# State-space scan, windowed attention and routed expert layers over eight sequences

A Trainium2 kernel in raw Bass, and a series of changes to it. Each change is traced through the code, then its result is given.

The kernel runs eight sequences through a state-space block (`Ssm`), a windowed attention block (`Att`) and two routed expert passes per sequence in the order of `ORDER`. Each engine's queue is built from a main loop over expert chunks, `chunk(c)`, with generator streams placed between chunks by the slot each one yields. The tensor queue fills the gate and up banks `pg` and `pu`, the scalar and vector queues turn them into `h_b`, and the down products land in `pd`, which `weigh` adds to the residual `xb`. The smaller products share one bank, `side_ps`, and attention shares two, `att_ps`; `Banks` numbers the turns in the order of the tensor queue and guards each with a full and a free semaphore. All other order between engines and DMAs comes from explicit semaphore counts.

## The inputs

The reference program's inputs, by name, type and shape:

~~~text
L0_attn_a_x: float32 [8, 512, 128]
L0_attn_a_W_in: float32 [128, 128]
L0_attn_a_Kx: float32 [64, 1, 3]
L0_attn_a_Kz: float32 [64, 1, 3]
L0_attn_a_W_xproj: float32 [24, 64]
L0_attn_a_W_dt: float32 [64, 8]
L0_attn_a_b_dt: float32 [64]
L0_attn_a_A_log: float32 [64, 8]
L0_attn_a_D: float32 [64]
L0_attn_a_W_out: float32 [128, 128]
L0_attn_b_Wq: float32 [128, 128]
L0_attn_b_bq: float32 [128]
L0_attn_b_Wk: float32 [128, 128]
L0_attn_b_bk: float32 [128]
L0_attn_b_Wv: float32 [128, 128]
L0_attn_b_bv: float32 [128]
L0_attn_b_Wo: float32 [128, 128]
L0_attn_b_bo: float32 [128]
L0_ffn_w_router: float32 [128, 8]
L0_ffn_w_gating: float32 [128, 8]
L0_ffn_w_gate: float32 [8, 128, 512]
L0_ffn_w_up: float32 [8, 128, 512]
L0_ffn_w_down: float32 [8, 512, 128]
~~~

## The kernel

This version passes the check below. Parts that the changes do not touch are left out, as marked.

~~~python
import contextlib
import numpy as np
import concourse.bass as bass
from concourse import mybir
from concourse.alu_op_type import AluOpType as ALU
F32 = mybir.dt.float32
F32R = mybir.dt.float32r
ACT = mybir.ActivationFunctionType
AX = mybir.AxisListType.X
B, L, D = 8, 512, 128
P = 128
TT = L // P
INNER, DSTATE, DTRANK = 64, 8, 8
KT = INNER * DSTATE // P
HEADS, HD = 16, 8
CHUNK, LEFT = 10, 25
QT = 100
NQT = -(-L // QT)
KW = QT + LEFT + 1
E, F = 8, 512
NCH = E * F // P
CPE = F // P
LAG = 4
EPS = 1e-5
NEG = -1e30
ORDER = [(0, 1), (1, 1), (2, 1)] + [p for b in range(3, B) for p in ((b - 3, 2), (b, 1))] + [(b, 2) for b in (5, 6, 7)]
MAIN_OF = {p: m for m, p in enumerate(ORDER)}
NM = len(ORDER)
NC = NCH * NM
SETUP = 40
NXB = 4
NH = 8
T_HEAD = [-9, 25] + [NCH * m - 8 for m in range(2, NM)]
T_END = [NCH * (m + 1) + LAG + 1.5 for m in range(NM)]
def _ssm_slots(i):
    if i == 0:
        return dict(ln=-33, win=-31, dt=-26, k=(-24, -21.5, -19, -16.5), y=-10.5)
    if i == 1:
        return dict(ln=1.5, win=3.5, dt=6, k=(9, 12, 15, 18), y=23.5)
    if i == 2:
        return dict(ln=30, win=32.5, dt=36, k=(40, 43, 46, 49), y=54.5)
    o = NCH * (2 * i - 4)
    return dict(ln=o - 8, win=o - 5, dt=o + 1, k=(o + 7, o + 13, o + 26, o + 32), y=o + 42)
T_SSM = [_ssm_slots(i) for i in range(B)]
T_ATT = [38 + 55 * b for b in range(B)]
ATT_PACE = [2.6] + [3.0] * (B - 2) + [2.5]
_COLS = {}
def _layout():
    at = 0
    for name, n in (("w_bc", 16), ("w_dtx", 128), ("w_dt", 128), ("w_q", 128), ("w_k", 128), ("w_v", 128),
                    ("w_in", 128), ("k_conv", 3),
                    ("b_dt", 1), ("a_log", KT), ("d_skip", 1), ("w_out_y", 128), ("w_out_z", 128),
                    ("w_route", 2 * E), ("b_q", 1), ("b_k", 1),
                    ("b_v", 1), ("w_o", 128), ("b_o", 128), ("ident", 128),
                    ("mask", KW), ("lo_ssm", 1), ("bc_sign", 1)):
        _COLS[name] = (at, n)
        at += n
    return at
NPACK = _layout()
NRAW = _COLS["w_in"][0]
def build(nc, x_d, pack_d, wg_d, wu_d, wd_d, out_d):
    ctx = contextlib.ExitStack()
    with ctx:
        def sb(name, shape, dt=F32):
            return ctx.enter_context(nc.sbuf_tensor(name, shape, dt))
        def sem(name):
            s = ctx.enter_context(nc.semaphore(name))
            sems.append(s)
            return s
        sems = []
        pack = sb("pack", [P, NPACK - NRAW])
        def pk(name):
            at, n = _COLS[name]
            return pack[:, at - NRAW:at - NRAW + n] if at >= NRAW else raw[:, at:at + n]
# ... lines 75 to 84 left out
        xb = [sb(f"x{i}", [P, TT, D]) for i in range(NXB)]
        xn_ffn = sb("ffn_rows", [P, TT, D])
        fx = [sb(f"ffn_x{s}", [P, L]) for s in range(2)]
        fxh = [sb(f"ffn_x_hi{s}", [P, L], F32R) for s in range(2)]
        fxl = [sb(f"ffn_x_lo{s}", [P, L], F32R) for s in range(2)]
        h_b = sb("h", [P, NH, L])
        u_b = sb("staged", [P, 3, L])
        ln_buf = {k: (sb(f"bn6_{k}", [P, TT, 6]), sb(f"mv_{k}", [P, TT, 2]), sb(f"rstd_{k}", [P, TT]))
                  for k in ("ssm_ln", "att_ln", "ffn_ln")}
        lg = sb("route", [P, TT, 2, E])
        lmax = sb("route_max", [P, TT, 2])
        mix = [sb(f"mix{s}", [P, TT, E]) for s in range(2)]
        cws = sb("mix_sums", [P, TT, 4])
        arena = sb("arena", [P, 10, L])
        xb2, zb, delta, tot, cv, sxT = (arena[:, i, :] for i in range(6))
        btile, ctile = ([arena[:, i + s, :] for s in range(2)] for i in (6, 8))
        bc_t = sb("bc_rows", [2 * DSTATE, L])
        bc_d = [nc.dram_tensor(f"bc_spread{s}", (2 * DSTATE, L), F32, kind="Internal").ap() for s in range(2)]
        x_raw = arena[:, 3, :].rearrange("p (t d) -> p t d", t=TT)
        dec = arena[:, 4:6, :]
        xn_ssm = arena[:, 0, :].rearrange("p (t d) -> p t d", t=TT)
        raw = u_b[:, 1:3, :].rearrange("p a b -> p (a b)")[:, 0:NRAW]
        xs = sb("xs_lo", [P, L], F32R)[:, :]
        xsm = arena[:, 2, :].bitcast(F32R)
        NU = 8 * KW
        N_V, N_S = NQT * HEADS * 40, max(2 * NU, 4 * L)
        with contextlib.ExitStack() as shared:
            qk_s = shared.enter_context(nc.sbuf_tensor("qk_parts", [P, 2, 2, L], F32R))
# ... lines 113 to 128 left out
        XW = L + 2
        with contextlib.ExitStack() as shared:
            ax = shared.enter_context(nc.sbuf_tensor("attn_x", [P, 2, XW], F32R))
# ... lines 132 to 136 left out
        pg = [ctx.enter_context(nc.psum_tensor(f"pg{i}", [P, L], F32)) for i in range(2)]
        pu = [ctx.enter_context(nc.psum_tensor(f"pu{i}", [P, L], F32)) for i in range(2)]
        pd = ctx.enter_context(nc.psum_tensor("pd", [P, L], F32))
        att_ps = [ctx.enter_context(nc.psum_tensor(f"att_ps{i}", [P, L], F32)) for i in range(2)]
        side_ps = [ctx.enter_context(nc.psum_tensor("side_ps", [P, L], F32))]
        packed, raw_loaded, stored = sem("packed"), sem("raw_loaded"), sem("stored")
        res_loaded = [sem(f"res_loaded{i}") for i in range(NXB)]
        w_loaded, wd_loaded = [sem(f"w_loaded{i}") for i in range(NH)], sem("wd_loaded")
        w_hi, w_lo, w_small, w_prep, wdt_full = sem("w_hi"), [sem("w_lo0"), sem("w_lo1")], sem("w_small"), sem("w_prep"), sem("wdt_full")
        pads_set, bias_full = sem("pads_set"), sem("bias_full")
        raw_packed, sel_set, bc_full = sem("raw_packed"), sem("sel_set"), sem("bc_full")
        g_full, u_full, gate_done, h_done = sem("g_full"), sem("u_full"), sem("gate_done"), sem("h_done")
        down_done, summed = sem("down_done"), sem("summed")
        att_full, att_free = ([sem(f"att_{v}{i}") for i in range(2)] for v in ("full", "free"))
        side_full, side_free = [sem("side_full")], [sem("side_free")]
        ln_sems = {k: (sem(f"{k}_stats"), sem(f"{k}_rstd"), sem(f"{k}_rows")) for k in ("ssm_ln", "att_ln", "ffn_ln")}
        fx_hi, fx_f32, route_exp, mix_ready = sem("fx_hi"), sem("fx_f32"), sem("route_exp"), sem("mix_ready")
        bc_out = sem("bc_out")
        silu_x, xs_m, xs_done = sem("silu_x"), sem("xs_m"), sem("xs_done")
        dt_soft, delta_done = sem("dt_soft"), sem("delta_done")
        bx_done, dec_exp, scan_done = sem("bx_done"), sem("dec_exp"), sem("scan_done")
        dec_clip = sem("dec_clip")
        y_part, y_done, b_moved, c_moved = sem("y_part"), sem("y_done"), [sem("b_moved0"), sem("b_moved1")], [sem("c_moved0"), sem("c_moved1")]
        x_hi, qk_hi, qk_moved = sem("x_hi"), sem("qk_hi"), sem("qk_moved")
        att_done = sem("att_done")
        s_max, s_sub, s_exp, x2_bias = sem("s_max"), sem("s_sub"), sem("s_exp"), sem("x2_bias")
        act_step, dve_step, pool_step = sem("act_step"), sem("dve_step"), sem("pool_step")
        class Chain:
            def __init__(self, eng, s):
                self.eng, self.s, self.n = eng, s, 0
            def count(self, ins):
                self.n += 1
                ins.then_inc(self.s, 1)
            def wait(self):
                self.eng.wait_ge(self.s, self.n)
            def __call__(self, ins):
                self.count(ins)
                self.wait()
        class Banks:
            def __init__(self, ps, full, free):
                self.banks, self.full, self.freed, self.n = ps, full, free, {}
            def at(self, name):
                u, n = self.n[name], len(self.banks)
                return u % n, u // n + 1
            def take(self, pe, name):
                u = self.n[name] = len(self.n)
                i, turn = self.at(name)
                if turn > 1:
                    pe.wait_ge(self.freed[i], turn - 1)
                return self.banks[i]
            def ps(self, name):
                return self.banks[self.at(name)[0]]
            def fill(self, ins, name):
                ins.then_inc(self.full[self.at(name)[0]], 1)
            def wait(self, eng, name):
                i, turn = self.at(name)
                eng.wait_ge(self.full[i], turn)
            def free(self, ins, name):
                ins.then_inc(self.freed[self.at(name)[0]], 1)
            def wait_free(self, eng, name):
                i, turn = self.at(name)
                eng.wait_ge(self.freed[i], turn)
        ab = Banks(att_ps, att_full, att_free)
        b = Banks(side_ps, side_full, side_free)
        def split3(out, w, x_parts, first=True, last=True):
            nc.tensor.matmul(out, w[0], x_parts[0], start=first, stop=False)
            nc.tensor.matmul(out, w[0], x_parts[1], start=False, stop=False)
            return nc.tensor.matmul(out, w[1], x_parts[0], start=False, stop=last)
        def tok(rows_d, i):
            return rows_d[i].rearrange("(t p) d -> p t d", p=P)
        def rows(x):
            return x[:, :, :].rearrange("p t d -> p (t d)")
# ... lines 209 to 222 left out
        def norm_pool(pool, link, kind, k):
            stats, rstd_done, _ = ln_sems[kind]
            _, mv, rstd = ln_buf[kind]
            pool.wait_ge(stats, TT * (k + 1))
            link(nc.gpsimd.tensor_scalar(rstd[:, :], mv[:, :, 1], EPS, None, ALU.add))
            nc.gpsimd.tensor_tensor(rstd[:, :], rstd[:, :], half[:, :], ALU.pow).then_inc(rstd_done, 1)
        def norm_pe(pe, b, kind, k, name, xn):
            ps = b.take(pe, name)
            pe.wait_ge(ln_sems[kind][2], TT * (k + 1))
            for t in range(TT):
                last = nc.tensor.transpose(ps[:, t * P:(t + 1) * P], xn[:, t, :], ident)
            b.fill(last, name)
        class Head:
            @staticmethod
            def pe(pe, link, m):
                t0, slot = T_HEAD[m], m % 2
                yield t0 + 2.5
                norm_pe(pe, b, "ffn_ln", m, ("ln2", m), xn_ffn)
                yield t0 + 4.5
                name = ("route", m)
                ps = b.take(pe, name)
                pe.wait_ge(fx_f32, m + 1)
                for t in range(TT):
                    last = nc.tensor.matmul(ps[:, t * 2 * E:(t + 1) * 2 * E], fx[slot][:, t * P:(t + 1) * P],
                                            pk("w_route"), start=True, stop=True)
                b.fill(last, name)
            @staticmethod
            def act(act, link, m):
                t0, slot = T_HEAD[m], m % 2
                yield t0 + 3
                b.wait(act, ("ln2", m))
                ps = b.ps(("ln2", m))
                nc.scalar.copy(fx[slot][:, :], ps[:, :]).then_inc(fx_f32, 1)
                nc.scalar.copy(fxh[slot][:, :], ps[:, :]).then_inc(fx_hi, 1)
                yield t0 + 6
                b.wait_free(act, ("route", m))
                nc.scalar.activation(lg[:, :, 0, :], lg[:, :, 0, :], ACT.Exp).then_inc(route_exp, 1)
                nc.scalar.activation(lg[:, :, 1, :], lg[:, :, 1, :], ACT.Exp, scale=10.0).then_inc(route_exp, 1)
            @staticmethod
            def dve(dve, link, m):
# ... lines 263 to 280 left out
                link.count(nc.vector.reduce_sum(cws[:, :, 0:2], lg[:, :, :, :], AX))
                link(nc.vector.tensor_tensor(cw[:, :, :], lg[:, :, 0, :], lg[:, :, 1, :], ALU.mult))
                link.count(nc.vector.tensor_tensor(cws[:, :, 2], cws[:, :, 0], cws[:, :, 1], ALU.mult))
                link(nc.vector.reduce_sum(cws[:, :, 3], cw[:, :, :], AX))
                link(nc.vector.scalar_tensor_tensor(cws[:, :, 2], cws[:, :, 2], 1e-9, cws[:, :, 3], ALU.mult, ALU.add))
                link(nc.vector.reciprocal(cws[:, :, 2], cws[:, :, 2]))
                nc.vector.tensor_tensor(cw[:, :, :], cw[:, :, :], cws[:, :, 2].unsqueeze(2).broadcast_to([P, TT, E]),
                                        ALU.mult).then_inc(mix_ready, 1)
            @staticmethod
            def pool(pool, link, m):
                yield T_HEAD[m]
                norm_pool(pool, link, "ffn_ln", m)
        class Ssm:
            @staticmethod
            def pe(pe, link, i):
# ... lines 296 to 304 left out
                    pe.wait_ge(w_small, 1)
                pe.wait_ge(xs_done, i + 1)
                ps = b.take(pe, ("dt", i))
                for v in range(2):
                    last = nc.tensor.matmul(ps[:, :], wdt[v][:, :], xs, start=v == 0, stop=v == 1)
                b.fill(last, ("dt", i))
                ps = b.take(pe, ("bc", i))
                for v in range(2):
                    last = nc.tensor.matmul(ps[0:2 * DSTATE, :], wbc[v][:, :], xs, start=v == 0, stop=v == 1)
                b.fill(last, ("bc", i))
                if i == 0:
                    for k in range(KT):
                        yield at["k"][k] - 0.5
# ... lines 318 to 327 left out
                for t in range(TT):
                    nc.tensor.matmul(ps[:, t * P:(t + 1) * P], zb[0:INNER, t * P:(t + 1) * P],
                                     pk("w_out_z")[0:INNER, :], start=t == 0, stop=False)
                pe.wait_ge(y_done, KT * (i + 1))
                for t in range(TT):
                    last = nc.tensor.matmul(ps[:, t * P:(t + 1) * P], tot[:, t * P:(t + 1) * P], pk("w_out_y"),
# ... lines 334 to 336 left out
            def act(act, link, i):
# ... lines 338 to 341 left out
                yield at["win"] + 2
                b.wait_free(act, ("win", i))
                nc.scalar.activation(xb2[0:INNER, :], cv[0:INNER, :], ACT.Silu).then_inc(silu_x, 1)
                nc.scalar.activation(xb2[INNER:P, :], cv[0:INNER, :], ACT.Silu).then_inc(silu_x, 1)
                nc.scalar.activation(zb[0:INNER, :], cv[INNER:P, :], ACT.Silu).then_inc(silu_x, 1)
                act.wait_ge(silu_x, 3 * i + 2)
                nc.scalar.activation(xsm, xb2, ACT.Copy, scale=pk("lo_ssm")).then_inc(xs_m, 1)
                yield at["dt"] + 0.5
                b.wait_free(act, ("dt", i))
                link.count(nc.scalar.activation(delta, delta, ACT.Exp))
                b.wait(act, ("bc", i))
                b.free(nc.scalar.activation(bc_t[:, :], b.ps(("bc", i))[0:2 * DSTATE, :], ACT.Tanh,
                                            scale=pk("bc_sign")[0:2 * DSTATE, :]), ("bc", i))
                link.wait()
                nc.scalar.activation(delta, delta, ACT.Ln, bias=1.0).then_inc(dt_soft, 1)
                for k in range(KT):
                    yield at["k"][k] + 0.5
                    if k == 0:
                        act.wait_ge(delta_done, i + 1)
                    if k >= 2:
                        act.wait_ge(y_part, KT * i + k - 1)
                    nc.scalar.activation(dec[:, k % 2, :], delta, ACT.Exp, scale=neg_a[:, k:k + 1]).then_inc(dec_exp, 1)
                    if i == 0:
                        act.wait_ge(bc_full, 2 * k + 1)
                        if k >= 2:
                            act.wait_ge(scan_done, k - 1)
                        nc.scalar.copy(btile[k % 2], pg[k % 2][:, :]).then_inc(b_moved[k % 2], 16)
                        act.wait_ge(bc_full, 2 * k + 2)
                        if k >= 2:
                            act.wait_ge(y_done, k - 1)
                        nc.scalar.copy(ctile[k % 2], pu[k % 2][:, :]).then_inc(c_moved[k % 2], 16)
            @staticmethod
            def dve(dve, link, i):
# ... lines 375 to 380 left out
                yield at["win"] + 1
                b.wait(dve, ("win", i))
                ps, kc = b.ps(("win", i)), pk("k_conv")
                link(nc.vector.tensor_scalar(cv, ps[:, :], kc[:, 1:2], None, ALU.mult))
# ... lines 385 to 390 left out
                yield at["dt"] + 0.5
                b.wait(dve, ("dt", i))
                b.free(nc.vector.tensor_scalar(delta, b.ps(("dt", i))[:, :], pk("b_dt"), 20.0, ALU.add, ALU.min),
                       ("dt", i))
                yield at["dt"] + 1.5
                dve.wait_ge(dt_soft, i + 1)
                nc.vector.tensor_scalar(delta, delta, 1e-4, 1.0, ALU.max, ALU.min).then_inc(delta_done, 1)
                def scan(k):
                    d, bt = dec[:, k % 2, :], btile[k % 2]
                    dve.wait_ge(dec_clip, KT * i + k + 1)
                    dve.wait_ge(bx_done, KT * i + k + 1)
                    link(nc.vector.scalar_tensor_tensor(bt, d, 1.0, bt, ALU.subtract, ALU.mult))
                    nc.vector.tensor_tensor_scan(d, d, bt, 0.0, ALU.mult, ALU.add).then_inc(scan_done, 1)
                def total(k):
                    dve.wait_ge(y_part, KT * i + k + 1)
                    if k == 0:
                        ins = nc.vector.scalar_tensor_tensor(tot, xb2, pk("d_skip"), ctile[0], ALU.mult, ALU.add)
                    else:
                        dve.wait_ge(y_done, KT * i + k)
                        ins = nc.vector.tensor_tensor(tot, tot, ctile[k % 2], ALU.add)
                    ins.then_inc(y_done, 1)
                for k in range(KT):
                    yield at["k"][k] + 2.5
                    scan(k)
                    if i == 0 and k:
                        total(k - 1)
                    if i and k == 0:
                        yield at["k"][k] + 5
                        total(k)
                if i == 0:
                    yield at["k"][-1] + 5
                    total(KT - 1)
                yield at["y"] + 1
# ... lines 424 to 427 left out
            @staticmethod
            def sp(sp, link, i):
                at = T_SSM[i]
                bc_r = bc_d[i % 2]
                yield at["dt"] + 1
                b.wait_free(sp, ("bc", i))
                sp.dma_start(bc_r, bc_t[:, :]).then_inc(bc_out, 16)
                for k in range(KT):
                    n = KT * i + k
                    yield at["k"][k] - 2
                    if k == 0:
                        sp.wait_ge(bc_out, 16 * i)
                    sp.wait_ge(scan_done, n - 1)
                    sp.dma_start(btile[k % 2], bc_r[2 * k:2 * k + 2, :].unsqueeze(1)
                                 .broadcast_to([2, INNER, L])).then_inc(b_moved[k % 2], 16)
                    yield at["k"][k]
                    sp.wait_ge(y_done, n - 1)
                    sp.dma_start(ctile[k % 2], bc_r[DSTATE + 2 * k:DSTATE + 2 * k + 2, :].unsqueeze(1)
                                 .broadcast_to([2, INNER, L])).then_inc(c_moved[k % 2], 16)
            @staticmethod
            def pool(pool, link, i):
                at = T_SSM[i]
                yield at["ln"] - 2
                norm_pool(pool, link, "ssm_ln", i)
                def with_b(k):
                    pool.wait_ge(b_moved[k % 2], 16 * ((KT * i + k) // 2 + 1))
                    nc.gpsimd.tensor_tensor(btile[k % 2], btile[k % 2], xb2, ALU.mult).then_inc(bx_done, 1)
                def clip(k):
                    d = dec[:, k % 2, :]
                    pool.wait_ge(dec_exp, KT * i + k + 1)
                    nc.gpsimd.tensor_scalar(d, d, 1e-4, 1.0, ALU.max, ALU.min).then_inc(dec_clip, 1)
                def with_c(k):
                    pool.wait_ge(c_moved[k % 2], 16 * ((KT * i + k) // 2 + 1))
                    pool.wait_ge(scan_done, KT * i + k + 1)
                    nc.gpsimd.tensor_tensor(ctile[k % 2], ctile[k % 2], dec[:, k % 2, :], ALU.mult).then_inc(y_part, 1)
                for k in range(KT):
                    yield at["k"][k] + 1.5
                    clip(k)
                    with_b(k)
                    if i == 0 and k:
                        with_c(k - 1)
                    if i:
                        yield at["k"][k] + 3.5
                        with_c(k)
                        if k:
                            pool.wait_ge(y_part, KT * i + k + 1)
                            pool.wait_ge(y_done, KT * i + k)
                            nc.gpsimd.tensor_tensor(tot, tot, ctile[k % 2], ALU.add).then_inc(y_done, 1)
                if i == 0:
                    yield at["k"][-1] + 3.5
                    with_c(KT - 1)
        UNITS = [(i, p) for i in range(NQT) for p in range(2)]
        NUNIT = len(UNITS)
        def size(i):
            nq = min(QT, L - i * QT)
            left = LEFT if i else 0
            return nq, nq + left, i * QT - left, LEFT - left
        class Att:
            @staticmethod
            def at(j, n):
                return T_ATT[j] + 13.5 + n * ATT_PACE[j]
            @staticmethod
            def end(j):
                return Att.at(j, NUNIT + 1)
            @staticmethod
            def pe(pe, link, j):
# ... lines 494 to 514 left out
                def scores(n):
                    i, p = UNITS[n]
                    nq, nk, k0, _ = size(i)
                    nke = nk + nk % 2
                    for rr in range(2):
                        r, name = 2 * p + rr, ("s", j, n, rr)
                        ps = ab.take(pe, name)
                        for g in range(4):
                            last = nc.tensor.matmul(ps[0:nq, g * KW:g * KW + nke],
                                                    q3[32 * r:32 * r + 32, g, i * QT:i * QT + nq],
                                                    k3[32 * r:32 * r + 32, g, k0:k0 + nke], start=True, stop=True)
                        ab.fill(last, name)
                yield at(1 / 6)
                pe.wait_ge(qk_moved, 16 * 32 * (j + 1))
                scores(0)
                for n in range(NUNIT):
                    i, p = UNITS[n]
                    nq, nk, _, _ = size(i)
                    if n + 1 < NUNIT:
                        yield at(n + 7 / 6)
# ... lines 535 to 594 left out
            def dve(dve, link, j):
# ... lines 596 to 606 left out
                for w, v in enumerate("qk"):
                    dve.wait_ge(qk_hi, 2 * j + w + 1)
                    ab.free(nc.vector.scalar_tensor_tensor(qk_s[:, w, 1, :], ab.ps((v, j))[:, :], pk("b_" + v),
                                                           qk_s[:, w, 0, :].bitcast(F32), ALU.add, ALU.subtract), (v, j))
# ... lines 611 to 620 left out
                        ab.free(nc.vector.tensor_copy(v_t[0:nk, 5, :, 0:HD], vps[0:nk, 1, :, :]), ("v", j, 1))
                def masked(n):
                    i, p = UNITS[n]
                    nq, nk, _, m0 = size(i)
                    mask = pk("mask")[:, m0:m0 + nk]
                    if n == 0:
                        dve.wait_ge(qk_moved, 16 * 32 * (j + 1))
                    if n >= 2:
                        ab.wait(dve, ("t", j, n - 2, 1))
                    for rr in range(2):
                        name = ("s", j, n, rr)
                        ab.wait(dve, name)
                        ps = ab.ps(name)[0:nq, 0:4 * KW].rearrange("p (g k) -> p g k", g=4)[:, :, 0:nk]
# ... lines 634 to 636 left out
                def maxima(n):
                    nq, nk, _, _ = size(UNITS[n][0])
                    ab.wait_free(dve, ("s", j, n, 0))
                    ab.wait_free(dve, ("s", j, n, 1))
                    if n >= 1:
                        dve.wait_ge(s_sub, NUNIT * j + n)
                    nc.vector.reduce_max(smax[0:nq, :, :], s_u[n % 2][0:nq, :, :, 0:nk], AX).then_inc(s_max, 1)
                def normalised(n):
                    i, p = UNITS[n]
                    nq = size(i)[0]
                    name = ("o", j, n)
                    ab.wait(dve, name)
                    ps, to = ab.ps(name), attT[:, i * QT:i * QT + nq]
                    link(nc.vector.reciprocal(rinv[:, 0:nq], ps[:, P:P + nq]))
                    ab.free(nc.vector.tensor_tensor((to, att_part[:, 0:nq])[p], ps[:, 0:nq], rinv[:, 0:nq], ALU.mult), name)
                    if p == 1:
                        ab.wait_free(dve, ("o", j, n - 1))
                        ab.wait_free(dve, name)
                        nc.vector.tensor_tensor(to, to, att_part[:, 0:nq], ALU.add).then_inc(att_done, 1)
                for n in range(NUNIT + 2):
                    yield at(n)
# ... lines 658 to 665 left out
                ab.wait(dve, ("proj", j))
                dve.wait_ge(x2_bias, j + 1)
                ab.free(nc.vector.tensor_tensor(rows(x), ab.ps(("proj", j))[:, :], rows(x), ALU.add), ("proj", j))
                ab.wait_free(dve, ("proj", j))
            @staticmethod
            def sp(sp, link, j):
                for w, (v, dst, parts) in enumerate((("q", q3, (0, 0, 1, 1)), ("k", k3, (0, 1, 0, 1)))):
                    for g in range(4):
                        yield T_ATT[j] + 7 + 2 * w + 0.5 * g
                        if g == 0:
                            ab.wait_free(sp, (v, j))
                        for i, part in enumerate(parts):
                            sp.dma_start(dst[i::4, g, 0:L].bitcast(F32),
                                         qk_s[32 * g:32 * g + 32, w, part, :].bitcast(F32)).then_inc(qk_moved, 16)
            @staticmethod
            def pool(pool, link, j):
                x = xb[j % NXB]
                yield T_ATT[j]
                norm_pool(pool, link, "att_ln", j)
                yield T_ATT[j] + 9
                pool.wait_ge(ln_sems["att_ln"][2], TT * (j + 1))
                nc.gpsimd.tensor_tensor(x[:, :, :], x[:, :, :], pk("b_o").unsqueeze(1).broadcast_to([P, TT, D]),
                                        ALU.add).then_inc(x2_bias, 1)
                for n in range(NUNIT):
                    i, p = UNITS[n]
                    nq, nk, _, _ = size(i)
                    yield Att.at(j, n + 2 / 3)
                    pool.wait_ge(s_max, NUNIT * j + n + 1)
                    for rr in range(2):
                        u = s_u[n % 2][0:nq, rr, :, 0:nk]
                        ins = nc.gpsimd.tensor_tensor(u, u, smax[0:nq, rr, :].unsqueeze(2).broadcast_to([nq, 4, nk]),
                                                      ALU.subtract)
                        if rr == 0:
                            link(ins)
                        else:
                            ins.then_inc(s_sub, 1)
        def load_x(sp, link, i):
            if i:
                yield T_SSM[i]["ln"] - 3
                b.wait(sp, ("y", i - 1))
                sp.dma_start(x_raw[:, :, :], tok(x_d, i)).then_inc(raw_loaded, 16)
            else:
                yield -SETUP
            if i < NXB:
                sp.dma_start(xb[i][:, :, :], tok(x_d, i)).then_inc(res_loaded[i], 16)
        def store(sp, link, i):
            yield T_END[MAIN_OF[i, 2]]
            sp.wait_ge(summed, E * TT * (MAIN_OF[i, 2] + 1))
            sp.dma_start(tok(out_d, i), xb[i % NXB][:, :, :]).then_inc(stored, 16)
            if i + NXB < B:
                yield T_END[MAIN_OF[i, 2]] + 1.5
                sp.wait_ge(stored, 16 * (i + 1))
                sp.dma_start(xb[i % NXB][:, :, :], tok(x_d, i + NXB)).then_inc(res_loaded[i % NXB], 16)
        def w_part(j, v):
            return (wg, wu)[j // E][v][:, CPE * (j % E):CPE * (j % E + 1), :].rearrange("p a b -> p (a b)")
# ... lines 721 to 725 left out
            def run(c):
                while streams:
                    first = min(streams, key=lambda s: s[0])
                    if first[0] > c:
                        return
                    slot = next(first[1], None)
                    if slot is None:
                        streams.remove(first)
                    else:
                        first[0] = max(first[0], slot)
# ... lines 736 to 740 left out
        def downs(c):
            d = c - LAG
            return [x for x in ((d - 1, d), (d,), (d,), ())[(d - 1) % CPE] if 0 <= x < NC]
        with nc.Block() as block:
            @block.tensor
            def _(pe):
                def chunk(c):
# ... lines 748 to 754 left out
                    if c < NC:
                        m = c // NCH
                        if c % NCH == 0:
                            pe.wait_ge(fx_hi, m + 1)
                            b.wait_free(pe, ("ln2", m))
                        if c >= 2:
                            pe.wait_ge(gate_done, c - 1)
                        split3(pg[c % 2][:, :], [w[:, c % NCH, :] for w in wg],
                               (fxh[m % 2][:, :], fxl[m % 2][:, :])).then_inc(g_full, 1)
                    d = c - 1
                    if 0 <= d < NC:
                        m = d // NCH
                        if d >= 2:
                            pe.wait_ge(h_done, d - 1)
                        split3(pu[d % 2][:, :], [w[:, d % NCH, :] for w in wu],
                               (fxh[m % 2][:, :], fxl[m % 2][:, :])).then_inc(u_full, 1)
                    yield
                    for d in downs(c):
                        pe.wait_ge(h_done, d + 1)
                        if d % CPE == 0 and d:
                            pe.wait_ge(summed, TT * (d // CPE))
# ... lines 776 to 787 left out
            @block.sync
            def _(sp):
                sp.dma_start(x_raw[:, :, :], tok(x_d, 0)).then_inc(raw_loaded, 16)
                sp.dma_start(pack[:, :], pack_d[:, NRAW:NPACK]).then_inc(packed, 16)
                sp.dma_start(raw, pack_d[:, 0:NRAW]).then_inc(raw_packed, 16)
                def chunk(c):
                    j = c + SETUP - 1
                    if 0 <= j < 2 * E:
                        if j >= NH:
                            sp.wait_ge(w_lo[j % 2], (j - NH) // 2 + 1)
                        sp.dma_start(h_b[:, j % NH, :], (wg_d, wu_d)[j // E][j % E]).then_inc(w_loaded[j % NH], 16)
                    e = c + SETUP - 1 - 2 * E
                    if 0 <= e < E:
                        sp.dma_start(wd[:, CPE * e:CPE * (e + 1), :],
                                     wd_d[e].rearrange("(c p) h -> p c h", p=P)).then_inc(wd_loaded, 16)
                interleave([(load_x, i) for i in range(B)] + [(store, i) for i in range(B)] + [(Ssm.sp, i) for i in range(1, B)]
                           + [(Att.sp, j) for j in range(B)], sp, None, chunk)
                sp.wait_ge(stored, 16 * B)
            @block.scalar
            def _(act):
                link = Chain(act, act_step)
                def split_w(j):
                    act.wait_ge(w_loaded[j % NH], 16 * (j // NH + 1))
                    nc.scalar.copy(w_part(j, 0), h_b[:, j % NH, :]).then_inc(w_hi, 1)
                def chunk(c):
                    if c < 0:
# ... lines 814 to 816 left out
                    if c < NC:
                        act.wait_ge(g_full, c + 1)
                        if c == 0:
                            act.wait_ge(w_lo[0], E)
                            act.wait_ge(w_lo[1], E)
                            act.wait_ge(w_small, 2)
                        if c >= NH:
                            act.wait_ge(down_done, c - NH + 1)
                        nc.scalar.activation(h_b[:, c % NH, :], pg[c % 2][:, :], ACT.Silu).then_inc(gate_done, 1)
                    yield
                def small_weights(act, link, k):
                    yield -SETUP
                    act.wait_ge(w_prep, 1)
                    link(nc.scalar.activation(neg_a[:, :], neg_a[:, :], ACT.Exp, scale=-1.0))
                    nc.scalar.activation(neg_a[:, :], neg_a[:, :], ACT.Ln, bias=1.0).then_inc(w_prep, 1)
# ... lines 832 to 834 left out
            def _(dve):
                link = Chain(dve, dve_step)
                def weigh(e):
                    m = e // E
                    x = xb[ORDER[m][0] % NXB]
                    if e % E == 0:
                        dve.wait_ge(mix_ready, m + 1)
                    dve.wait_ge(down_done, CPE * (e + 1))
                    for t in range(TT):
                        if e:
                            dve.wait_ge(summed, TT * (e - 1) + t + 1)
                        nc.vector.scalar_tensor_tensor(x[:, t, :], pd[:, t * P:(t + 1) * P],
                                                       mix[m % 2][:, t, e % E:e % E + 1], x[:, t, :],
                                                       ALU.mult, ALU.add).then_inc(summed, 1)
                def split_w(j):
                    dve.wait_ge(w_hi, j + 1)
                    nc.vector.tensor_tensor(w_part(j, 1), h_b[:, j % NH, :], w_part(j, 0).bitcast(F32),
                                            ALU.subtract).then_inc(w_lo[1], 1)
                def chunk(c):
                    if c < 0:
                        j = c + SETUP - 8
                        if 0 <= j < 2 * E and j % 2:
                            split_w(j)
                        return
                    d = c - 2
                    if 0 <= d < NC:
                        h = h_b[:, d % NH, :]
                        dve.wait_ge(gate_done, d + 1)
                        dve.wait_ge(u_full, d + 1)
                        nc.vector.tensor_tensor(h, h, pu[d % 2][:, :], ALU.mult).then_inc(h_done, 1)
                    d = c - 1 - LAG
                    if d >= 0 and d % CPE == CPE - 1:
                        weigh(d // CPE)
                    yield
                def small_weights(dve, link, k):
                    def both(dst, src):
                        link(nc.vector.tensor_copy(dst[0], src))
                        link(nc.vector.tensor_tensor(dst[1], src, dst[0].bitcast(F32), ALU.subtract))
                    mv = ln_buf["att_ln"][1]
                    yield T_SSM[0]["ln"] - 1.5
                    dve.wait_ge(packed, 16)
                    link(nc.vector.tensor_scalar(mv[:, 0:TT, 0], pk("a_log"), -1.0, None, ALU.mult))
                    nc.vector.tensor_tensor(neg_a[:, :], mv[:, 0:TT, 0], pk("a_log"), ALU.max).then_inc(w_prep, 1)
                    nc.vector.tensor_copy(sel.rearrange("p (n i) -> p n i", i=INNER),
                                          ident[0:2 * DSTATE, 0:2 * DSTATE].unsqueeze(2)
                                          .broadcast_to([2 * DSTATE, 2 * DSTATE, INNER])).then_inc(sel_set, 1)
                    yield T_SSM[0]["ln"] + 0.5
                    dve.wait_ge(raw_packed, 16)
                    both([w[:, :] for w in wbc], pk("w_bc"))
                    dve.wait_ge(wdt_full, 1)
                    link(nc.vector.tensor_copy(u_b[:, 0, 0:P], pg[0][:, 0:P]))
                    both([w[:, :] for w in wdt], u_b[:, 0, 0:P])
                    dve.wait_ge(bias_full, 1)
                    link(nc.vector.tensor_tensor(pk("b_o"), pg[1][:, 0:P], pk("b_o"), ALU.add))
                    dve.wait_ge(w_prep, 2)
                    link(nc.vector.scalar_tensor_tensor(neg_a[:, :], pk("a_log"), 0.0, neg_a[:, :], ALU.max, ALU.add))
                    nc.vector.tensor_scalar(neg_a[:, :], neg_a[:, :], -1.0, -1e-4, ALU.mult, ALU.add).then_inc(w_small, 1)
                    dve.wait_ge(w_small, 1)
                    yield T_SSM[0]["y"]
                    both([w[:, :] for w in wq], pk("w_q"))
                    both([w[:, :] for w in wk], pk("w_k"))
                    link(nc.vector.tensor_copy(wv[0][:, :], pk("w_v")))
                    nc.vector.tensor_tensor(wv[1][:, :], pk("w_v"), wv[0][:, :].bitcast(F32), ALU.subtract).then_inc(w_small, 1)
# ... lines 898 to 900 left out
            def _(pool):
                link = Chain(pool, pool_step)
                def split_w(j):
                    pool.wait_ge(w_hi, j + 1)
                    nc.gpsimd.tensor_tensor(w_part(j, 1), h_b[:, j % NH, :], w_part(j, 0).bitcast(F32),
                                            ALU.subtract).then_inc(w_lo[0], 1)
                def chunk(c):
                    if c < 0:
                        j = c + SETUP - 8
                        if 0 <= j < 2 * E and j % 2 == 0:
                            split_w(j)
                        return
                    yield
                nc.gpsimd.memset(half[:, :], -0.5).then_inc(pads_set, 1)
                nc.gpsimd.memset(v_t[:, :, :, :], 0.0).then_inc(pads_set, 1)
                nc.gpsimd.memset(ones[:, :, :], 0.0).then_inc(pads_set, 1)
                pool.wait_ge(pads_set, 3)
                for r in range(4):
                    nc.gpsimd.memset(ones[:, r % 2, 8 * r:8 * r + 8], 1.0).then_inc(pads_set, 1)
                for buf in (axh[:, L:XW], axl[:, L:XW], k3[:, :, L:XW]):
                    nc.gpsimd.memset(buf.bitcast(F32), 0.0).then_inc(pads_set, 1)
                pool.wait_ge(pads_set, 10)
                interleave([(Ssm.pool, i) for i in range(B)] + [(Att.pool, j) for j in range(B)]
                           + [(Head.pool, m) for m in range(NM)], pool, link, chunk)
# ... lines 925 to 930 left out
    def put(name, a):
        at, n = _COLS[name]
        a = np.asarray(a)
        out[:a.shape[0], at:at + a.shape[1]] = a
# ... lines 935 to 964 left out
def kernel(**inputs):
    import concourse.bacc as bacc
    from concourse.bass_utils import run_bass_kernel_spmd as run
    w = {k: np.asarray(v) for k, v in inputs.items()}
    arrays = {"x": w["L0_attn_a_x"], "pack": _pack(w), "w_gate": w["L0_ffn_w_gate"],
              "w_up": w["L0_ffn_w_up"], "w_down": w["L0_ffn_w_down"]}
    nc = bacc.Bacc("TRN2", target_bir_lowering=False, num_devices=1, dynamic_dma_scratch_size=256)
    aps = [nc.dram_tensor("in_" + n, a.shape, F32, kind="ExternalInput").ap() for n, a in arrays.items()]
    out = nc.dram_tensor("out", (B, L, D), F32, kind="ExternalOutput").ap()
    build(nc, *aps, out)
    r = run(nc, [{"in_" + n: np.ascontiguousarray(a) for n, a in arrays.items()}], core_ids=[0])
    return r.results[0]["out"]
~~~

## The check

Each version is built for the chip and then run in the instruction-level simulator with its race detector on. The run must end, and the outputs must be finite and agree with the reference within bounds. A version can fail by a data race (a PSUM bank conflict among them), a semaphore race, a deadlock, NaN or inf, wrong values, a read of memory that it has not written, or a refusal by the build. The simulator fills memory that was never written with NaN and refuses most reads of bytes that still belong to an earlier tile.

## Change 1, to the kernel above

~~~diff
--- before.py
+++ after.py
@@ -40,7 +40,7 @@
     if i == 2:
         return dict(ln=30, win=32.5, dt=36, k=(40, 43, 46, 49), y=54.5)
     o = NCH * (2 * i - 4)
-    return dict(ln=o - 8, win=o - 5, dt=o + 1, k=(o + 7, o + 13, o + 26, o + 32), y=o + 42)
+    return dict(ln=o - 8, win=o - 6.5, dt=o + 1, k=(o + 7, o + 13, o + 26, o + 32), y=o + 42)
 T_SSM = [_ssm_slots(i) for i in range(B)]
 T_ATT = [38 + 55 * b for b in range(B)]
 ATT_PACE = [2.6] + [3.0] * (B - 2) + [2.5]
@@ -99,6 +99,7 @@
         xb2, zb, delta, tot, cv, sxT = (arena[:, i, :] for i in range(6))
         btile, ctile = ([arena[:, i + s, :] for s in range(2)] for i in (6, 8))
         bc_t = sb("bc_rows", [2 * DSTATE, L])
+        qk_d = [nc.dram_tensor(f"qk_rows{s}", (2, 2, P, L), F32, kind="Internal").ap() for s in range(2)]
         bc_d = [nc.dram_tensor(f"bc_spread{s}", (2 * DSTATE, L), F32, kind="Internal").ap() for s in range(2)]
         x_raw = arena[:, 3, :].rearrange("p (t d) -> p t d", t=TT)
         dec = arena[:, 4:6, :]
@@ -158,6 +159,7 @@
         dec_clip = sem("dec_clip")
         y_part, y_done, b_moved, c_moved = sem("y_part"), sem("y_done"), [sem("b_moved0"), sem("b_moved1")], [sem("c_moved0"), sem("c_moved1")]
         x_hi, qk_hi, qk_moved = sem("x_hi"), sem("qk_hi"), sem("qk_moved")
+        qk_out = [[sem(f"{v}_{part}_out") for part in ("hi", "lo")] for v in "qk"]
         att_done = sem("att_done")
         s_max, s_sub, s_exp, x2_bias = sem("s_max"), sem("s_sub"), sem("s_exp"), sem("x2_bias")
         act_step, dve_step, pool_step = sem("act_step"), sem("dve_step"), sem("pool_step")
@@ -308,6 +310,8 @@
                 for v in range(2):
                     last = nc.tensor.matmul(ps[:, :], wdt[v][:, :], xs, start=v == 0, stop=v == 1)
                 b.fill(last, ("dt", i))
+                if i >= 2:
+                    yield at["dt"] + 0.5
                 ps = b.take(pe, ("bc", i))
                 for v in range(2):
                     last = nc.tensor.matmul(ps[0:2 * DSTATE, :], wbc[v][:, :], xs, start=v == 0, stop=v == 1)
@@ -349,6 +353,8 @@
                 yield at["dt"] + 0.5
                 b.wait_free(act, ("dt", i))
                 link.count(nc.scalar.activation(delta, delta, ACT.Exp))
+                if i >= 2:
+                    yield at["dt"] + 1
                 b.wait(act, ("bc", i))
                 b.free(nc.scalar.activation(bc_t[:, :], b.ps(("bc", i))[0:2 * DSTATE, :], ACT.Tanh,
                                             scale=pk("bc_sign")[0:2 * DSTATE, :]), ("bc", i))
@@ -525,7 +531,7 @@
                                                     k3[32 * r:32 * r + 32, g, k0:k0 + nke], start=True, stop=True)
                         ab.fill(last, name)
                 yield at(1 / 6)
-                pe.wait_ge(qk_moved, 16 * 32 * (j + 1))
+                pe.wait_ge(qk_moved, 16 * 8 * (j + 1))
                 scores(0)
                 for n in range(NUNIT):
                     i, p = UNITS[n]
@@ -624,7 +630,7 @@
                     nq, nk, _, m0 = size(i)
                     mask = pk("mask")[:, m0:m0 + nk]
                     if n == 0:
-                        dve.wait_ge(qk_moved, 16 * 32 * (j + 1))
+                        dve.wait_ge(qk_moved, 16 * 8 * (j + 1))
                     if n >= 2:
                         ab.wait(dve, ("t", j, n - 2, 1))
                     for rr in range(2):
@@ -669,14 +675,24 @@
                 ab.wait_free(dve, ("proj", j))
             @staticmethod
             def sp(sp, link, j):
-                for w, (v, dst, parts) in enumerate((("q", q3, (0, 0, 1, 1)), ("k", k3, (0, 1, 0, 1)))):
-                    for g in range(4):
-                        yield T_ATT[j] + 7 + 2 * w + 0.5 * g
-                        if g == 0:
+                qk_r = qk_d[j % 2]
+                yield T_ATT[j] + 7
+                if j >= 2:
+                    sp.wait_ge(qk_moved, 16 * 8 * (j - 1))
+                for w, v in enumerate("qk"):
+                    for part in range(2):
+                        yield T_ATT[j] + 7 + 0.5 * w
+                        if part == 0:
+                            sp.wait_ge(qk_hi, 2 * j + w + 1)
+                        else:
                             ab.wait_free(sp, (v, j))
-                        for i, part in enumerate(parts):
-                            sp.dma_start(dst[i::4, g, 0:L].bitcast(F32),
-                                         qk_s[32 * g:32 * g + 32, w, part, :].bitcast(F32)).then_inc(qk_moved, 16)
+                        sp.dma_start(qk_r[w, part], qk_s[:, w, part, :].bitcast(F32)).then_inc(qk_out[w][part], 16)
+                yield T_ATT[j] + 8
+                for w, (dst, parts) in enumerate(((q3, (0, 0, 1, 1)), (k3, (0, 1, 0, 1)))):
+                    for i, part in enumerate(parts):
+                        sp.wait_ge(qk_out[w][part], 16 * (j + 1))
+                        sp.dma_start(dst[i::4, :, 0:L].bitcast(F32),
+                                     qk_r[w, part].rearrange("(g e) l -> e g l", g=4)).then_inc(qk_moved, 16)
             @staticmethod
             def pool(pool, link, j):
                 x = xb[j % NXB]
~~~

The change stages the q and k parts through the DRAM buffers `qk_d`, with eight larger gathering DMAs per `j`, new `qk_out` semaphores and lower `qk_moved` thresholds, and it moves `win` and `bc` slots. Two things are to be checked: whether every read and reuse of `qk_s`, `qk_d`, `q3` and `k3` follows completion of the DMAs it depends on, and whether all engines keep a deadlock-free order over `side_ps`.

`Att.sp` copies part 0 out of `qk_s` after `sp.wait_ge(qk_hi, 2 * j + w + 1)` and part 1 after `ab.wait_free(sp, (v, j))`, which the vector write of `qk_s[:, w, 1, :]` posts. Each of the four `qk_out` semaphores gains 16 per `j`, and a gather waits for `16 * (j + 1)` on its source's own. Eight gathers add 128 per `j`, and both consumers wait for `16 * 8 * (j + 1)`, so by then `qk_s` is read and `q3` and `k3` are filled. `qk_d[j % 2]` is rewritten after `16 * 8 * (j - 1)`, all gathers of `j - 2`. Gathers of `j + 1` stand behind a vector free that follows `masked`'s waits on the score fills of `j`, so those reads are over.

For `i >= 3`, vector and scalar serve `win` at `o - 5.5` and `o - 4.5`. `ln2` is filled at `o - 5.5` and copied at `o - 5`; `route` follows at `o - 3.5`. At `dt`, the fill is at `o + 1`, the vector free and `bc` at `o + 1.5`, the scalar free at `o + 2`. Each of these consumers' slots is no earlier than its producer's, so these waits close no circle.

Verdict: it passes the check.

Result: the version passed the check.

## Change 2, to the kernel above

~~~diff
--- before.py
+++ after.py
@@ -40,7 +40,7 @@
     if i == 2:
         return dict(ln=30, win=32.5, dt=36, k=(40, 43, 46, 49), y=54.5)
     o = NCH * (2 * i - 4)
-    return dict(ln=o - 8, win=o - 5, dt=o + 1, k=(o + 7, o + 13, o + 26, o + 32), y=o + 42)
+    return dict(ln=o - 8, win=o - 6.5, dt=o + 1, k=(o + 7, o + 13, o + 26, o + 32), y=o + 42)
 T_SSM = [_ssm_slots(i) for i in range(B)]
 T_ATT = [38 + 55 * b for b in range(B)]
 ATT_PACE = [2.6] + [3.0] * (B - 2) + [2.5]
@@ -99,6 +99,7 @@
         xb2, zb, delta, tot, cv, sxT = (arena[:, i, :] for i in range(6))
         btile, ctile = ([arena[:, i + s, :] for s in range(2)] for i in (6, 8))
         bc_t = sb("bc_rows", [2 * DSTATE, L])
+        qk_d = [nc.dram_tensor(f"qk_rows{s}", (2, 2, P, L), F32, kind="Internal").ap() for s in range(2)]
         bc_d = [nc.dram_tensor(f"bc_spread{s}", (2 * DSTATE, L), F32, kind="Internal").ap() for s in range(2)]
         x_raw = arena[:, 3, :].rearrange("p (t d) -> p t d", t=TT)
         dec = arena[:, 4:6, :]
@@ -525,7 +526,7 @@
                                                     k3[32 * r:32 * r + 32, g, k0:k0 + nke], start=True, stop=True)
                         ab.fill(last, name)
                 yield at(1 / 6)
-                pe.wait_ge(qk_moved, 16 * 32 * (j + 1))
+                pe.wait_ge(qk_moved, 16 * 8 * (j + 1))
                 scores(0)
                 for n in range(NUNIT):
                     i, p = UNITS[n]
~~~

The change moves the `win` slot for `i >= 3` earlier, declares `qk_d`, and lowers the tensor queue's `qk_moved` threshold before `scores(0)`, while `Att.sp` keeps its DMAs. Two things are to be checked: whether the earlier `win` keeps a consistent order of `side_ps` turns across the engines, and whether `qk_moved` at `16 * 8 * (j + 1)` means that all of `q3` and `k3` for `j` has landed.

The `win` line acts only for `i >= 3`: with `i = 3`, `o` is 64 and the slot goes from 59 to 57.5. Attention 0 starts at `T_ATT[0] = 38`, with `Att.at(0, 0) = 51.5`, ahead of it. No line of `Att.sp` names `qk_d`. The threshold decides.

`Att.sp` still issues 2 x 4 x 4 = 32 DMAs per `j`, sixteen for `q3` and then sixteen for `k3`, each with `.then_inc(qk_moved, 16)`: 512 per `j`. For `j = 0` the tensor queue now waits for 128, the worth of eight. Within `Att.sp` the sync queue waits only on `ab.wait_free(sp, (v, j))` at `g == 0`, so transfers of both tensors can be in flight together. The Trainium skill's DMA page says that completion is not FIFO per issuing engine, so 128 can be met by the first eight or by increments from the `k` half. The wait names no definite set of transfers, which is a semaphore race.

The data is at risk too. The first eight fill only `g` 0 and 1 of `q3`, while `scores(0)` reads all four groups and `k3`. Those matmuls stand behind the ambiguous wait.

Verdict: it fails with a semaphore race.

Result: the version failed with a semaphore race.

~~~text
SemaphoreRace: PE (I-871) waits for semaphore $170 qk_moved >= 128, which can be met by SP (I-11544) (incremented it to 16), SP (I-11545) (incremented it to 32), SP (I-11546) (incremented it to 48), SP (I-11547) (incremented it to 64), SP (I-11548) (incremented it to 80), SP (I-11549) (incremented it to 96), SP (I-11550) (incremented it to 112), SP (I-11551) (incremented it to 128) and also by SP (I-11566) (incremented it to 288), SP (I-11567) (incremented it to 304), SP (I-11568) (incremented it to 320), SP (I-11569) (incremented it to 336), SP (I-11570) (incremented it to 352), SP (I-11571) (incremented it to 368), SP (I-11572) (incremented it to 384), SP (I-11573) (incremented it to 400): on hardware the wait may pass after either.
~~~

## Change 3, on top of change 1

~~~diff
--- before.py
+++ after.py
@@ -630,7 +630,7 @@
                     nq, nk, _, m0 = size(i)
                     mask = pk("mask")[:, m0:m0 + nk]
                     if n == 0:
-                        dve.wait_ge(qk_moved, 16 * 8 * (j + 1))
+                        dve.wait_ge(qk_moved, 16 * 32 * (j + 1))
                     if n >= 2:
                         ab.wait(dve, ("t", j, n - 2, 1))
                     for rr in range(2):
~~~

The change raises the vector queue's `qk_moved` threshold at `n == 0` in `masked` to `16 * 32 * (j + 1)`, leaving the DMAs and the tensor queue's threshold alone. Two things are to be checked: whether the DMAs in `Att.sp` that can be issued by then bring `qk_moved` to that value, and whether `masked(0)` writes `s_u` only after the transfers reading memory it shares have finished.

Per `j`, `Att.sp` issues four gathers into `q3` and four into `k3`, each adding 16 to `qk_moved`, so 128 per `j`. The tensor queue's wait for `16 * 8` passes at `j = 0`. The vector queue now wants `16 * 32`, or 512, which takes the gathers of `j` 0 to 3.

The gathers of `j = 1` stand on the sync queue behind `ab.wait_free(sp, ("q", 1))`. That free is posted by the vector `scalar_tensor_tensor` into `qk_s` of `j = 1`. Attention 0 ends at `Att.end(0) = 85.3` and attention 1 starts at 93, so that instruction is behind `masked(0)` of `j = 0` on the same in-order queue. Vector waits for sync and sync for vector, with the count at 128. The sync queue even stops sooner, in `load_x` at slot 53, on `b.wait(sp, ("y", 2))`. With `maxima(0)` unreached, `s_max` stays 0, the Pool queue waits for 1, and `s_sub` never rises.

As for `s_u`, all four `qk_out` copies have already finished at 128, so nothing is overwritten early. The wait never passes, and the kernel deadlocks.

Verdict: it deadlocks.

Result: the version deadlocked.

~~~text
DeadlockException: Deadlock detected!
simulate(): machine quiescent with 55 timeline(s) still parked — deadlock:
  core 0 I-11574: parked on SemWait { wait: SyncWait { sync_type: semaphore, id: 137, ant_name: Some("side_full"), wait_mode: sem_ge_imm, wait_value: Some(19), wait_reg: None }, receive_overhead_ns: 0 }
  core 0 I-12178: parked on SemWait { wait: SyncWait { sync_type: semaphore, id: 177, ant_name: Some("s_sub"), wait_mode: sem_ge_imm, wait_value: Some(1), wait_reg: None }, receive_overhead_ns: 8 }
  core 0 I-12180: parked on DeviceAcquire { device: Engine { engine: Activation, component: WAIT_STAGE }, role: OTHER, parts: DeviceParts { mask: 65535, mode: 0 } }
[cut]
~~~
